# A change to a kernel

A Trainium2 kernel in raw Bass. Each change is traced through the code before it is run; then its result is given, and at the end why.

## The inputs

From the reference program:

~~~python
kernel_name = 'mk_adj_resnorm_d1_adj_r2_350559'
_drawn_inputs = setup_inputs
def setup_inputs(seed: int=0):
    np.random.seed(seed)
    _w = jnp.asarray
    def _rec_inputs():
        import jax
        import jax.numpy as jnp
        _gk = jax.random.key(seed)
        x = -0.006082 + 1.001 * jax.random.normal(jax.random.fold_in(_gk, 1), (32, 256, 64), jnp.float32)
        _a = jax.random.bernoulli(jax.random.fold_in(_gk, 2), 0.0078125, (32, 256, 256))
        _a = jnp.logical_or(_a, jnp.swapaxes(_a, -1, -2))
        _a = jnp.logical_or(_a, jnp.eye(256, dtype=bool))
        _af = _a.astype(jnp.float32)
        _af = _af * jax.random.uniform(jax.random.fold_in(_gk, 3), (32, 256, 256), jnp.float32, 0.05, 4.42607)
        adj = _af
        return (x, adj)
    x, adj = _rec_inputs()
    def _L0_gnn_setup():
        import jax, jax.numpy as jnp
        import numpy as np
        key = jax.random.key(seed)
        ks = jax.random.split(key, 6)
        B, N, F, H, O = (2, 256, 64, 192, 64)
        x = jax.random.normal(ks[0], (B, N, F), dtype=jnp.float32)
        adj = jax.random.normal(ks[1], (B, N, N), dtype=jnp.float32)
        W1 = jax.random.normal(ks[2], (2 * F, H), dtype=jnp.float32) * (1.0 / np.sqrt(2 * F))
        b1 = jax.random.normal(ks[3], (H,), dtype=jnp.float32) * 0.02
        W2 = jax.random.normal(ks[4], (H, O), dtype=jnp.float32) * (1.0 / np.sqrt(H))
        b2 = jax.random.normal(ks[5], (O,), dtype=jnp.float32) * 0.02
        return {'x': x, 'adj': adj, 'W1': W1, 'b1': b1, 'W2': W2, 'b2': b2}
    _L0_gnn_all = _L0_gnn_setup()
    _L0_gnn_in = {k: v for k, v in _L0_gnn_all.items() if k in ('W1', 'b1', 'W2', 'b2')}
    del _L0_gnn_all
    return {'x': x, 'adj': adj, 'L0_gnn_W1': _L0_gnn_in['W1'], 'L0_gnn_b1': _L0_gnn_in['b1'], 'L0_gnn_W2': _L0_gnn_in['W2'], 'L0_gnn_b2': _L0_gnn_in['b2']}
def setup_inputs(seed=0):
    import zlib
    import numpy as np
    out = dict(_drawn_inputs(seed))
    spreads = {}
    factors = {'L0_gnn_b1': 3.735}
    for name, (base, spread) in spreads.items():
        noise = np.random.default_rng([zlib.crc32(name.encode()), seed]).standard_normal(out[name].shape)
        drawn = base * np.exp(spread * noise) if base else spread * noise
        out[name] = jnp.asarray(drawn.astype(out[name].dtype))
    for name, factor in factors.items():
        out[name] = (out[name] * factor).astype(out[name].dtype)
    return out
~~~

## The kernel

This version passes the check below. Parts that the changes do not touch are left out, as marked.

~~~python
from contextlib import ExitStack
import numpy as np
import concourse.bass as bass
from concourse import mybir
ALU = mybir.AluOpType
ACT = mybir.ActivationFunctionType
F32 = mybir.dt.float32
BF16 = mybir.dt.bfloat16
F16 = mybir.dt.float16
I32 = mybir.dt.int32
AX = mybir.AxisListType
GRAPHS, N, F, H, O = 32, 256, 64, 192, 64
EPS = 1e-5
P = 128
NT = N // P
# ... lines 16 to 21 stand in the diff
START = [sum(CAPS[:s]) for s in range(len(CAPS))]
COLS = sum(CAPS)
BIG_SLOTS = len(CAPS) - NSMALL
def slots_given(rank):
    return sum(c > rank for c in CAPS)
UNITS = [
# ... lines 28 to 39 left out
NU = len(UNITS)
BANKS = 3
# ... lines 42 to 50 left out
NHOT = BIG_SLOTS + 1
GENERAL_STEPS = 7
CONSTS = {}
def constants():
    p = np.arange(P)[:, None]
    node = np.arange(TILES * P)[None, :] % N
# ... lines 57 to 64 stand in the diff
            np.repeat(MARK + BIG_SLOTS + np.arange(NSMALL), SMALL)[None, :], (P, NSMALL * SMALL)),
        marks=np.broadcast_to(MARK + np.arange(N)[None, :], (P, N)),
# ... lines 67 to 72 left out
    return np.ascontiguousarray(np.concatenate(list(parts.values()), axis=1).astype(np.float32))
class Pair:
    def __init__(self, i, offset, general=False):
        base = PAIRS if general else 0
        self.n = 2 * i + (offset + base)
        self.half = i + (offset + base) // 2
        self.side = offset % 2
        self.data = 2 * i + offset
        self.general = general
        self.i, self.offset = i, offset
    def follows(self, k):
        return not isinstance(self.n, int) or self.n >= k
    def next(self):
        return Pair(self.i, self.offset + 1, self.general)
    def prev(self):
        return Pair(self.i, self.offset - 1, self.general)
def build(nc, x, xT, adj, w1, b1, w2, b2, consts, out):
# ... lines 90 to 93 left out
    with ExitStack() as ctx:
        def sb(name, shape, dt=F32):
            return ctx.enter_context(nc.sbuf_tensor(name, shape, dt))
        def bank(name):
            return ctx.enter_context(nc.psum_tensor(name, [P, 512], F32))
        def sem(name):
            return ctx.enter_context(nc.semaphore(name))
        def both(name, shape, dt=F32):
            return [sb(f"{name}{s}", shape, dt) for s in range(2)]
        cst = sb("cst", [P, consts.shape[1]])
        def const(name):
# ... lines 105 to 111 stand in the diff
        ones = sb("ones", [P, P], BF16)
        small_marks = sb("small_marks", [P, NSMALL * SMALL], F16)
        w1a = sb("w1a", [F, H])
        w1b = sb("w1b", [F, H])
        w1ab = sb("w1ab", [F, H])
        w1n = sb("w1n", [F, H])
        b1m = sb("b1m", [P, 1])
# ... lines 119 to 154 stand in the diff
        st = both("st", [P, N])
        NTMP = 3
# ... lines 157 to 168 left out
        bx0, bx1, bx2, bx3 = (bank(f"bx{i}") for i in range(4))
        by = bank("by")
# ... lines 171 to 182 stand in the diff
        maskT_ready = sem("maskT_ready")
        maskT_copied = sem("maskT_copied")
# ... lines 185 to 200 stand in the diff
        shifted = sem("shifted")
        clamped, reduced = sem("clamped"), sem("reduced")
        added = sem("added")
        permT_ready, permT_copied = sem("permT_ready"), sem("permT_copied")
        y_ready, y_copied = sem("y_ready"), sem("y_copied")
        z_ready, z_added = sem("z_ready"), sem("z_added")
# ... lines 207 to 213 left out
        def general_loop(eng, body, after=None):
# ... lines 215 to 225 left out
        def _(eng):
            eng.dma_start(cst[:, :], consts[:, :]).then_inc(consts_loaded, 16)
            def load_adj(pair):
                if not pair.general and pair.follows(2):
                    eng.wait_ge(masks_ready, pair.n - 1)
                eng.dma_start(adj_sb[pair.side][:, :, :], adj_v[pair.data]).then_inc(adj_loaded[pair.side], 16)
            def load_xT(pair):
                if not pair.general and pair.follows(2):
                    eng.wait_ge(v_ready, 2 * (pair.n - 1))
# ... lines 235 to 251 stand in the diff
            load_x(Pair(0, 0))
            eng.dma_start(w1a[:, :], w1[0:F, :]).then_inc(weights_loaded, 16)
            eng.dma_start(w1b[:, :], w1[F:2 * F, :]).then_inc(weights_loaded, 16)
            for half in range(2):
                rows = slice(half * HT, half * HT + HT)
                eng.dma_start(b1t[rows, :], b1[P:H].rearrange("(h one) -> h one", one=1)).then_inc(weights_loaded, 16)
# ... lines 258 to 274 stand in the diff
            def general(pair):
# ... lines 276 to 284 left out
        def _(eng):
            def split_x(pair):
# ... lines 287 to 289 left out
                eng.tensor_tensor(xr[:, :, :], x_sb[pair.side][:, :, :], xh[:, :, :],
                                  ALU.subtract).then_inc(xr_ready, 1)
# ... lines 292 to 322 stand in the diff
            with eng.Fori(1, PAIRS // 2) as i:
                prepare(Pair(i, 0))
                prepare(Pair(i, 1))
            eng.wait_ge(over_added, PAIRS + 1)
            eng.tensor_copy(over_int[:, :], over_sum[:, :]).then_inc(over_all, 1)
            general_loop(eng, prepare)
# ... lines 329 to 339 stand in the diff
                    eng.wait_ge(xs_ready, pair.n)
                eng.copy(xh[:, :, :], x_sb[pair.side][:, :, :]).then_inc(xh_ready, 1)
            def middle_x(pair):
                eng.wait_ge(xr_ready, pair.n + 1)
                eng.copy(xm[:, :, :], xr[:, :, :]).then_inc(xm_ready, 1)
# ... lines 345 to 351 left out
            def copy_slots(pair):
                if not pair.general and pair.follows(1):
                    eng.wait_ge(hot_ready, NHOT * pair.n)
                for g, b in enumerate((bx0, bx1)):
# ... lines 356 to 371 stand in the diff
                    eng.wait_ge(u_ready, 2 * pair.n)
                eng.copy(xs[:, :], bx2[0:F, :]).then_inc(xs_copied, 1)
            def copy_u(pair):
                if not pair.general and pair.follows(2):
# ... lines 376 to 385 stand in the diff
                    eng.wait_ge(gathered, NU * (pair.n - 1))
# ... lines 387 to 396 stand in the diff
                    eng.wait_ge(z_ready, pair.n)
                eng.copy(permT[:, :, :].rearrange("p t n -> p (t n)"), bx3[:, :].bitcast(BF16)).then_inc(permT_copied, 1)
            def copy_y(pair):
                eng.wait_ge(y_ready, pair.n + 1)
                if pair.follows(1):
                    eng.wait_ge(z_ready, pair.n)
                eng.copy(y_sb[:, :, :].rearrange("p t o -> p (t o)"), by[:, 0:TILES * O]).then_inc(y_copied, 1)
            def deviation(pair):
                eng.wait_ge(moments_ready, 5 * (pair.n + 1))
                if pair.follows(1):
                    eng.wait_ge(rstd_ready, pair.n)
# ... lines 408 to 434 stand in the diff
            with eng.Fori(1, PAIRS // 2 - 1) as i:
                body(Pair(i, 0))
# ... lines 437 to 440 left out
            def general(pair):
                body(pair.prev(), finish=False)
                body(pair.next(), prepare=False)
            general_loop(eng, general)
# ... lines 445 to 453 stand in the diff
                    eng.matmul(bx0[:, c * P:c * P + P], deg16[pair.side][:, c:c + 1].to_broadcast([P, P]),
                               ident[:, :], start=True, stop=False)
                    last = eng.matmul(bx0[:, c * P:c * P + P], ones[0:1, :], tie_row[0:1, c * P:c * P + P],
                                      start=False, stop=True)
# ... lines 458 to 465 stand in the diff
                            last = eng.matmul(b[:, k * N:k * N + N], mask[pair.side][:, g * NT + t, k * P:k * P + P],
                                              perm[pair.side][:, g * NT + t, :], start=(t == 0), stop=(t == NT - 1))
                    last.then_inc(maskT_ready, 1)
# ... lines 469 to 492 left out
            def sort_x(pair):
                eng.wait_ge(xl_ready, pair.n + 1)
                eng.wait_ge(maskT_copied, 2 * pair.n + 2)
                steps = [(t, part) for t in range(NT) for part in (xh, xm, xl)]
                for g in range(2):
                    for s, (t, part) in enumerate(steps):
                        last = eng.matmul(bx2[0:F, g * N:g * N + N], part[:, g * NT + t, :],
                                          perm[pair.side][:, g * NT + t, :], start=(s == 0),
                                          stop=(s == len(steps) - 1))
                last.then_inc(xs_ready, 1)
            def hidden_u(pair):
                eng.wait_ge(xs_copied, pair.n + 1)
                eng.wait_ge(slots_copied, 2 * pair.n + 2)
                eng.matmul(bx0[:, :], w1ab[:, 0:P], xs[:, :], start=True, stop=True).then_inc(u_ready, 1)
                for g in range(2):
                    last = eng.matmul(bx1[g * HT:g * HT + HT, 0:N], w1ab[:, P:H], xs[:, g * N:g * N + N],
                                      start=True, stop=True, skip_group_check=True)
# ... lines 510 to 517 stand in the diff
                                      w1n[0:F, :], start=True, stop=True)
                last.then_inc(v_ready, 1)
# ... lines 520 to 526 stand in the diff
                        for t in range(NT):
                            at = (g * NT + r) * N + t * P
                            last = eng.transpose(to[:, at:at + P], perm[pair.side][:, g * NT + t, r * P:r * P + P],
                                                 ident[:, :])
                last.then_inc(permT_ready, 1)
            def project(pair):
                if pair.general:
# ... lines 534 to 550 stand in the diff
                eng.wait_ge(permT_copied, pair.n + 1)
                for g in range(2):
                    for t in range(NT):
                        at = TILES * O + (g * NT + t) * O
                        for r in range(NT):
                            last = eng.matmul(by[:, at:at + O], permT[:, g * NT + r, t * P:t * P + P],
# ... lines 557 to 563 stand in the diff
                            last = eng.matmul(b[:, g * n:g * n + n], part[side][:, g * NT + k, 0:P],
                                              selection(g * NT + k), start=(s == 0), stop=(s == len(steps) - 1))
                else:
                    for s, (k, part) in enumerate(steps):
                        for g in range(2):
                            last = eng.matmul(b[g * HT:g * HT + HT, 0:n], part[side][:, g * NT + k, P:H],
# ... lines 570 to 572 left out
            def gather(pair, unit):
                tile, s0, s1, _ = UNITS[unit]
                c0, n = unit_cols(unit)
                if unit == 0:
                    eng.wait_ge(vl_ready, 2 * (pair.n + 1))
                eng.wait_ge(hot_ready, NHOT * pair.n + min(s1, NHOT))
                if unit >= BANKS:
                    eng.wait_ge(shifted, NSHIFT * pair.n + SHIFTS_BEFORE[unit - BANKS + 1])
                else:
                    before_it = max(u for u in range(NU) if u % BANKS == unit)
                    if pair.follows(1):
                        eng.wait_ge(shifted, NSHIFT * (pair.n - 1) + SHIFTS_BEFORE[before_it + 1])
# ... lines 585 to 627 stand in the diff
            body(Pair(0, 1))
# ... lines 629 to 650 left out
        def _(eng):
            eng.memset(over_sum[:, :], 0.0).then_inc(over_added, 1)
            for half in range(2):
# ... lines 654 to 688 stand in the diff
                if pair.follows(2):
                    eng.wait_ge(y_ready, pair.n - 1)
                side = pair.side
                if pair.general:
                    eng.memset(sm[side][:, :, :], 0.0).then_inc(sums_started, 2)
                    eng.memset(st[side][:, :], 0.0).then_inc(sums_started, 1)
                    return
                eng.scalar_tensor_tensor(out=sm[side][:, :, :].rearrange("p g r -> p (g r)"),
                                         in0=um[side][:, :, :].rearrange("p g r -> p (g r)"), scalar=0.0,
                                         in1=bx3[:, :], op0=ALU.max, op1=ALU.mult).then_inc(sums_started, 1)
                for g in range(2):
                    rows = slice(g * HT, g * HT + HT)
                    eng.scalar_tensor_tensor(out=st[side][rows, :], in0=ut[side][rows, :], scalar=0.0,
                                             in1=bx3[rows, g * N:g * N + N], op0=ALU.max,
# ... lines 703 to 714 stand in the diff
                    if pair.follows(2):
                        eng.wait_ge(gathered, NU * (pair.n - 1))
# ... lines 717 to 739 left out
            def shift(pair, unit):
                tile = UNITS[unit][0]
                side = pair.side
                eng.wait_ge(gathered, NU * pair.n + unit + 1)
                b, to = ring[unit % BANKS], tmp[unit % NTMP]
                for first, slots in UNITS[unit][3]:
                    cap = CAPS[first]
                    if tile == "main":
                        u = um[side][:, :, 0:cap].unsqueeze(2).broadcast_to([P, 2, slots, cap])
                    else:
                        u = ut[side][:, 0:cap].unsqueeze(1).broadcast_to([P, slots, cap])
                    eng.tensor_tensor(views(pair, unit, (first, slots), to), views(pair, unit, (first, slots), b),
                                      u, ALU.add).then_inc(shifted, 1)
            def add(pair, unit):
# ... lines 754 to 761 left out
                for first, slots in UNITS[unit][3]:
# ... lines 763 to 780 left out
                    else:
                        part, to = small_sum[:, 0, :], sums[:, 0:SMALL]
# ... lines 783 to 787 left out
                    eng.tensor_tensor(to, to, part, ALU.add).then_inc(added, 1)
                    done += 1
            def normalise(pair):
                side = pair.side
# ... lines 792 to 798 stand in the diff
                eng.wait_ge(stats_ready, TILES * (pair.n + 1))
                eng.tensor_tensor(apart[:, :], stats[:, :, 1], stats[:, :, 4], ALU.subtract).then_inc(moments_ready, 1)
                eng.tensor_tensor(within[:, :], stats[:, :, 2], stats[:, :, 5], ALU.add).then_inc(moments_ready, 1)
# ... lines 802 to 808 left out
            def scale(pair):
# ... lines 810 to 815 left out
                for c in range(TILES):
                    last = eng.tensor_scalar(o_sb[side][:, c, :], z[:, c, :], mean[:, c:c + 1], rstd[:, c:c + 1],
                                             ALU.subtract, ALU.mult)
# ... lines 819 to 828 stand in the diff
                new = pair.next()
                old = pair.prev()
                shift(pair, 0)
                if prepare:
# ... lines 833 to 874 stand in the diff
            body(Pair(0, 1))
# ... lines 876 to 938 left out
~~~

## The check

Each version is built for the chip and then run in the instruction-level simulator with its race detector on. The run must end, and the outputs must be finite and agree with the reference within bounds. A version can fail by a data race, a semaphore race, a deadlock, NaN or inf, wrong values, a read of memory that it has not written, or a refusal by the build. The simulator fills memory that was never written with NaN and refuses most reads of bytes that still belong to an earlier tile.

## Change 1, to the kernel above

~~~diff
--- before.py
+++ after.py
@@ -16,6 +16,11 @@
 PAIRS = GRAPHS // 2
 HT = H - P
 TILES = 2 * NT
+X_CHUNKS = 4
+TOP = 13
+LEAST_BOUND = 2.0 ** -80
+EXPONENT = 0x7F800000
+BIAS, MANTISSA = 127, 23
 MARK = 2 * N
 SMALL, NSMALL = 16, 8
 CAPS = [256, 256, 256, 224, 184, 128, 88, 48, 48] + [SMALL] * NSMALL
@@ -57,8 +62,9 @@
     parts = dict(
         ident=np.eye(P),
         iota=np.broadcast_to(np.arange(N)[None, :], (P, N)),
+        signs=np.broadcast_to(2 * np.arange(N)[None, :] - (N - 1), (P, N)),
         tie_row=np.broadcast_to((N - 1 - node) / N, (P, 2 * N)),
-        tie_col=(N - 1 - (np.arange(TILES)[None, :] % NT * P + p)) / N,
+        neg_tie_col=-(N - 1 - (np.arange(TILES)[None, :] % NT * P + p)) / N,
         neg_given=np.broadcast_to([-slots_given(r) for r in range(N)] * 2, (P, 2 * N)),
         before=(p < np.arange(P)[None, :]) + MARK * np.eye(P),
         small_marks=np.broadcast_to(
@@ -105,7 +111,7 @@
             at, n = CONSTS[name]
             return cst[:, at:at + n]
         ident = sb("ident", [P, P], BF16)
-        iota = sb("iota", [P, N], BF16)
+        signs = sb("signs", [P, N], BF16)
         tie_row = sb("tie_row", [P, 2 * N], BF16)
         neg_given = sb("neg_given", [P, 2 * N], BF16)
         before = sb("before", [P, P], BF16)
@@ -119,36 +125,50 @@
         b1t = sb("b1t", [P, 1])
         w2m = sb("w2m", [P, O])
         w2t = sb("w2t", [P, 2, O])
-        b2r = sb("b2r", [1, O])
+        b2b = sb("b2b", [P, O])
+        ones32 = sb("ones32", [P, P])
+        x_all = sb("x_all", [P, X_CHUNKS, GRAPHS * N * F // P // X_CHUNKS])
+        x_max = sb("x_max", [P, X_CHUNKS])
+        x_max1 = sb("x_max1", [P, 1])
+        x_top = sb("x_top", [1, 1])
+        w_abs = sb("w_abs", [F, H])
+        w_top = sb("w_top", [P, 1])
+        bound = sb("bound", [P, 1])
+        bound1 = sb("bound1", [P, 1])
+        power = sb("power", [P, 1], I32)
+        up_bits = sb("up_bits", [P, 1], I32)
+        down = sb("down", [P, 1])
+        w1s = sb("w1s", [F, H])
+        b1ms, b1ts = sb("b1ms", [P, 1]), sb("b1ts", [P, 1])
+        w2ms, w2ts = sb("w2ms", [P, O]), sb("w2ts", [P, 2, O])
         adj_sb = both("adj_sb", [P, TILES, N])
         x_sb = both("x_sb", [P, TILES, F])
         xT_sb = both("xT_sb", [F, 2 * N])
         mask = both("mask", [P, TILES, N], BF16)
         deg = both("deg", [P, TILES])
         deg16 = both("deg16", [P, TILES], BF16)
-        key = sb("key", [P, TILES])
+        neg_key = sb("neg_key", [P, TILES])
         rank = sb("rank", [P, TILES])
         junk = sb("junk", [P, TILES, N], BF16)
+        junk2 = sb("junk2", [P, TILES, N], BF16)
         perm = both("perm", [P, TILES, N], BF16)
         permT = sb("permT", [P, TILES, N])
         maskT = sb("maskT", [P, TILES, N], BF16)
         slotT = sb("slotT", [P, TILES, N], F16)
         hot = both("hot", [P, TILES, COLS], BF16)
-        excess = sb("excess", [1, 2 * N])
         excess_junk = sb("excess_junk", [1, 2 * N])
         over = sb("over", [1, 1])
         over_sum = sb("over_sum", [1, 1])
         over_int = sb("over_int", [1, 1], I32)
-        deg_row = both("deg_row", [1, 2 * N])
+        xb = both("xb", [P, TILES, F])
+        db = sb("db", [P, TILES, F])
         xh = sb("xh", [P, TILES, F], BF16)
         xm = sb("xm", [P, TILES, F], BF16)
         xl = sb("xl", [P, TILES, F], BF16)
         xr = sb("xr", [P, TILES, F])
         xs = sb("xs", [F, 2 * N])
-        vr = sb("vr", [P, TILES, H])
-        vh = both("vh", [P, TILES, H], BF16)
-        vm = both("vm", [P, TILES, H], BF16)
-        vl = both("vl", [P, TILES, H], BF16)
+        vh = both("vh", [P, TILES, H], F16)
+        vl = both("vl", [P, TILES, H], F16)
         um = both("um", [P, 2, N])
         ut = both("ut", [P, N])
         sm = both("sm", [P, 2, N])
@@ -171,12 +191,16 @@
         ring = [bank(f"ring{i}") for i in range(BANKS)]
         consts_loaded, weights_loaded = sem("consts_loaded"), sem("weights_loaded")
         consts_ready, weights_ready = sem("consts_ready"), sem("weights_ready")
+        x_all_loaded = [sem(f"x_all_loaded{c}") for c in range(X_CHUNKS)]
+        scale_step = sem("scale_step")
+        w_sums_ready, x_turned, x_top_spread = sem("w_sums_ready"), sem("x_turned"), sem("x_top_spread")
         adj_loaded = [sem(f"adj_loaded{s}") for s in range(2)]
         x_loaded = [sem(f"x_loaded{s}") for s in range(2)]
         xT_loaded = [sem(f"xT_loaded{s}") for s in range(2)]
         stored = [sem(f"stored{s}") for s in range(2)]
         masks_ready = sem("masks_ready")
         degrees_ready = sem("degrees_ready")
+        degrees_copied = sem("degrees_copied")
         keys_ready = sem("keys_ready")
         ranks_ready = sem("ranks_ready")
         perm_ready = sem("perm_ready")
@@ -185,16 +209,15 @@
         slots_ready = sem("slots_ready")
         slots_copied = sem("slots_copied")
         excess_ready = sem("excess_ready")
-        excess_copied = sem("excess_copied")
         over_ready = sem("over_ready")
         over_added = sem("over_added")
-        deg_row_ready = sem("deg_row_ready")
+        db_ready, xb_ready = sem("db_ready"), sem("xb_ready")
         xh_ready, xr_ready = sem("xh_ready"), sem("xr_ready")
         xm_ready, xl_ready = sem("xm_ready"), sem("xl_ready")
         xs_ready, xs_copied = sem("xs_ready"), sem("xs_copied")
         u_ready, u_copied = sem("u_ready"), sem("u_copied")
         v_ready, vh_ready = sem("v_ready"), sem("vh_ready")
-        vr_ready, vm_ready, vl_ready = sem("vr_ready"), sem("vm_ready"), sem("vl_ready")
+        vl_ready = sem("vl_ready")
         sums_started = sem("sums_started")
         hot_ready = sem("hot_ready")
         gathered = sem("gathered")
@@ -235,17 +258,16 @@
                 eng.dma_start(xT_sb[pair.side][:, :], xT_v[pair.data]).then_inc(xT_loaded[pair.side], 16)
             def load_x(pair):
                 if not pair.general and pair.follows(2):
-                    eng.wait_ge(z_added, pair.n - 1)
+                    eng.wait_ge(xb_ready, pair.n - 1)
                 eng.dma_start(x_sb[pair.side][:, :, :], x_v[pair.data]).then_inc(x_loaded[pair.side], 16)
             def store(pair):
                 eng.wait_ge(normed, pair.n + 1)
                 eng.dma_start(out_v[pair.data], o_sb[pair.side][:, :, :]).then_inc(stored[pair.side], 16)
-            def body(pair, first=False, ahead=2):
-                if ahead == 2:
+            def body(pair, first=False, ahead=True):
+                if ahead:
                     load_adj(pair.next().next())
                     load_xT(pair.next().next())
-                if ahead >= 1:
-                    load_x(pair.next())
+                    load_x(pair.next().next())
                 if not first:
                     store(pair.prev())
             load_adj(Pair(0, 0))
@@ -258,17 +280,22 @@
                 eng.dma_start(w2t[rows, half, :], w2[P:H, :]).then_inc(weights_loaded, 16)
             eng.dma_start(b1m[:, :], b1[0:P].rearrange("(h one) -> h one", one=1)).then_inc(weights_loaded, 16)
             eng.dma_start(w2m[:, :], w2[0:P, :]).then_inc(weights_loaded, 16)
-            eng.dma_start(b2r[:, :], b2.rearrange("(one o) -> one o", one=1)).then_inc(weights_loaded, 16)
+            eng.dma_start(b2b[:, :], b2.rearrange("(one o) -> one o", one=1).broadcast_to([P, O])
+                          ).then_inc(weights_loaded, 16)
+            x_all_v = x.rearrange("g n f -> (g n f)").rearrange("(p c m) -> p c m", p=P, c=X_CHUNKS)
+            for c in range(X_CHUNKS):
+                eng.dma_start(x_all[:, c, :], x_all_v[:, c, :]).then_inc(x_all_loaded[c], 16)
             load_xT(Pair(0, 0))
             load_adj(Pair(0, 1))
             load_xT(Pair(0, 1))
+            load_x(Pair(0, 1))
             body(Pair(0, 0), first=True)
             body(Pair(0, 1))
             with eng.Fori(1, (PAIRS - 2) // 2) as i:
                 body(Pair(i, 0))
                 body(Pair(i, 1))
-            body(Pair(0, PAIRS - 2), ahead=1)
-            body(Pair(0, PAIRS - 1), ahead=0)
+            body(Pair(0, PAIRS - 2), ahead=False)
+            body(Pair(0, PAIRS - 1), ahead=False)
             store(Pair(0, PAIRS - 1))
             for side in range(2):
                 eng.wait_ge(stored[side], 16 * (PAIRS // 2))
@@ -292,31 +319,25 @@
                 eng.wait_ge(xm_ready, pair.n + 1)
                 eng.wait_ge(xr_ready, pair.n + 1)
                 eng.tensor_tensor(xl[:, :, :], xr[:, :, :], xm[:, :, :], ALU.subtract).then_inc(xl_ready, 1)
-            def row_of_degrees(pair):
-                eng.wait_ge(excess_copied, pair.n + 1)
+            def residual(pair):
+                eng.wait_ge(degrees_ready, TILES * (pair.n + 1))
+                eng.tensor_tensor(db[:, :, :], deg[pair.side][:, :].unsqueeze(2).broadcast_to([P, TILES, F]),
+                                  b2b[:, :].unsqueeze(1).broadcast_to([P, TILES, F]), ALU.mult).then_inc(db_ready, 1)
+                eng.wait_ge(db_ready, pair.n + 1)
                 if pair.follows(2):
-                    eng.wait_ge(y_ready, pair.n - 1)
-                if pair.general:
-                    eng.tensor_tensor(deg_row[pair.side][:, :], excess[:, :],
-                                      ones[0:1, 0:1].to_broadcast([1, 2 * N]), ALU.mult).then_inc(deg_row_ready, 1)
-                    return
-                eng.tensor_tensor(deg_row[pair.side][:, :], excess[:, :], neg_given[0:1, :],
-                                  ALU.subtract).then_inc(deg_row_ready, 1)
+                    eng.wait_ge(z_added, pair.n - 1)
+                eng.tensor_tensor(xb[pair.side][:, :, :], db[:, :, :], x_sb[pair.side][:, :, :],
+                                  ALU.add).then_inc(xb_ready, 1)
+            def count_over(pair):
                 eng.wait_ge(over_ready, pair.n + 1)
                 eng.wait_ge(over_added, pair.n + 1)
                 eng.tensor_tensor(over_sum[:, :], over_sum[:, :], over[:, :], ALU.add).then_inc(over_added, 1)
-            def split_v(pair, g):
-                eng.wait_ge(vm_ready, 2 * pair.n + g + 1)
-                if not pair.general and pair.follows(2):
-                    eng.wait_ge(gathered, NU * (pair.n - 1))
-                c = slice(g * NT, g * NT + NT)
-                eng.tensor_tensor(vl[pair.side][:, c, :], vr[:, c, :], vm[pair.side][:, c, :],
-                                  ALU.subtract).then_inc(vl_ready, 1)
             def prepare(pair):
                 split_x(pair)
-                row_of_degrees(pair)
-                split_v(pair, 0)
-                split_v(pair, 1)
+                residual(pair)
+                if not pair.general:
+                    count_over(pair)
+            eng.wait_ge(weights_loaded, 16 * 9)
             eng.wait_ge(consts_ready, 7)
             prepare(Pair(0, 0))
             prepare(Pair(0, 1))
@@ -329,11 +350,25 @@
         @block.scalar
         def _(eng):
             eng.wait_ge(consts_loaded, 16)
-            for to, name in ((ident, "ident"), (iota, "iota"), (tie_row, "tie_row"), (neg_given, "neg_given"),
+            for to, name in ((ident, "ident"), (signs, "signs"), (tie_row, "tie_row"), (neg_given, "neg_given"),
                              (before, "before"), (small_marks, "small_marks")):
                 eng.copy(to[:, :], const(name)).then_inc(consts_ready, 1)
-            eng.wait_ge(weights_loaded, 16 * 9)
-            eng.mul(w1n[:, :], w1b[:, :], -1.0).then_inc(weights_ready, 1)
+            def degrees(pair):
+                eng.wait_ge(masks_ready, pair.n + 1)
+                if pair.follows(2):
+                    eng.wait_ge(xb_ready, pair.n - 1)
+                for c in range(TILES):
+                    eng.activation(junk[:, c, :], mask[pair.side][:, c, :], ACT.Copy,
+                                   accum_out=deg[pair.side][:, c:c + 1]).then_inc(degrees_ready, 1)
+            def ranks(pair):
+                eng.wait_ge(keys_ready, pair.n + 1)
+                if pair.follows(1):
+                    eng.wait_ge(perm_ready, pair.n)
+                for c in range(TILES):
+                    g = c // NT
+                    last = eng.activation(junk2[:, c, :], bx0[:, g * N:g * N + N], ACT.Sign,
+                                          bias=neg_key[:, c:c + 1], accum_out=rank[:, c:c + 1])
+                last.then_inc(ranks_ready, 1)
             def high_x(pair):
                 eng.wait_ge(x_loaded[pair.side], 16 * (pair.half + 1))
                 if pair.follows(1):
@@ -356,16 +391,10 @@
                     eng.wait_ge(slots_ready, 2 * pair.n + g + 1)
                     eng.copy(slotT[:, g * NT:g * NT + NT, :].rearrange("p t r -> p (t r)"),
                              b[:, :]).then_inc(slots_copied, 1)
-            def copy_excess(pair):
+            def look_over(pair):
                 eng.wait_ge(excess_ready, pair.n + 1)
-                if pair.follows(1):
-                    eng.wait_ge(deg_row_ready, pair.n)
-                eng.copy(excess[:, :], bx3[0:1, :]).then_inc(excess_copied, 1)
-                if not pair.general:
-                    eng.wait_ge(excess_copied, pair.n + 1)
-                    eng.wait_ge(over_added, pair.n + 1)
-                    eng.activation(excess_junk[:, :], excess[:, :], ACT.Relu,
-                                   accum_out=over[:, :]).then_inc(over_ready, 1)
+                eng.wait_ge(over_added, pair.n + 1)
+                eng.activation(excess_junk[:, :], bx3[0:1, :], ACT.Relu, accum_out=over[:, :]).then_inc(over_ready, 1)
             def copy_xs(pair):
                 eng.wait_ge(xs_ready, pair.n + 1)
                 if pair.follows(1):
@@ -376,10 +405,10 @@
                     eng.wait_ge(shifted, NSHIFT * (pair.n - 1))
                 eng.wait_ge(u_ready, 2 * pair.n + 1)
                 eng.activation(um[pair.side][:, :, :].rearrange("p g r -> p (g r)"), bx0[:, :], ACT.Identity,
-                               bias=b1m[:, 0:1]).then_inc(u_copied, 1)
+                               bias=b1ms[:, 0:1]).then_inc(u_copied, 1)
                 eng.wait_ge(u_ready, 2 * pair.n + 2)
                 eng.activation(ut[pair.side][:, :], bx1[:, 0:N], ACT.Identity,
-                               bias=b1t[:, 0:1]).then_inc(u_copied, 1)
+                               bias=b1ts[:, 0:1]).then_inc(u_copied, 1)
             def high_v(pair, g):
                 eng.wait_ge(v_ready, 2 * pair.n + g + 1)
                 if not pair.general and pair.follows(2):
@@ -387,10 +416,6 @@
                 b = (bx2, bx1)[g]
                 eng.copy(vh[pair.side][:, g * NT:g * NT + NT, :].rearrange("p t h -> p (t h)"),
                          b[:, 0:NT * H]).then_inc(vh_ready, 1)
-            def middle_v(pair, g):
-                eng.wait_ge(vr_ready, 2 * pair.n + g + 1)
-                eng.copy(vm[pair.side][:, g * NT:g * NT + NT, :],
-                         vr[:, g * NT:g * NT + NT, :]).then_inc(vm_ready, 1)
             def copy_permT(pair):
                 eng.wait_ge(permT_ready, pair.n + 1)
                 if pair.follows(1):
@@ -408,27 +433,28 @@
                 eng.activation(std[:, :], spread[:, :], ACT.Sqrt, scale=1.0 / O,
                                bias=const("eps")).then_inc(std_ready, 1)
             def body(pair, prepare=True, finish=True):
-                if prepare:
-                    new = pair.next()
+                new, old = pair.next(), pair.prev()
                 if finish:
-                    old = pair.prev()
                     copy_permT(old)
+                if prepare:
+                    high_v(new, 0)
+                    high_v(new, 1)
+                    high_x(new)
+                    degrees(new)
+                    middle_x(new)
+                if finish:
                     copy_y(old)
                 if prepare:
-                    high_x(new)
-                    middle_x(new)
+                    ranks(new)
                     copy_maskT(new)
                 if finish:
                     deviation(old)
                 if prepare:
-                    copy_excess(new)
                     copy_slots(new)
+                    if not pair.general:
+                        look_over(new)
                     copy_xs(new)
                     copy_u(new)
-                    high_v(new, 0)
-                    high_v(new, 1)
-                    middle_v(new, 0)
-                    middle_v(new, 1)
             body(Pair(0, -1), finish=False)
             body(Pair(0, 0), finish=False)
             body(Pair(0, 1))
@@ -445,9 +471,14 @@
         @block.tensor
         def _(eng):
             eng.wait_ge(consts_ready, 7)
-            eng.wait_ge(weights_ready, 4)
+            eng.wait_ge(scale_step, X_CHUNKS + 1)
+            eng.matmul(ring[0][:, 0:H], ones32[0:F, :], w_abs[:, :], start=True, stop=True).then_inc(w_sums_ready, 1)
+            eng.wait_ge(scale_step, X_CHUNKS + 2)
+            eng.matmul(ring[1][0:1, 0:P], x_max1[:, :], const("ident"), start=True, stop=True).then_inc(x_turned, 1)
+            eng.wait_ge(scale_step, X_CHUNKS + 4)
+            eng.matmul(ring[2][:, 0:1], ones32[0:1, :], x_top[:, :], start=True, stop=True).then_inc(x_top_spread, 1)
             def keys(pair):
-                eng.wait_ge(degrees_ready, 2 * (pair.n + 1))
+                eng.wait_ge(degrees_copied, 2 * (pair.n + 1))
                 if pair.follows(1):
                     eng.wait_ge(u_copied, 2 * pair.n)
                 for c in range(TILES):
@@ -458,8 +489,7 @@
                 last.then_inc(keys_ready, 1)
             def turn_masks(pair):
                 eng.wait_ge(perm_ready, pair.n + 1)
-                if pair.follows(1):
-                    eng.wait_ge(vr_ready, 2 * pair.n)
+                eng.wait_ge(vl_ready, 2 * (pair.n + 1))
                 for g, b in enumerate((bx1, bx2)):
                     for k in range(NT):
                         for t in range(NT):
@@ -510,8 +540,10 @@
                 last.then_inc(u_ready, 1)
             def hidden_v(pair, g):
                 eng.wait_ge(xT_loaded[pair.side], 16 * (pair.half + 1))
-                if g == 1:
-                    eng.wait_ge(u_copied, 2 * pair.n + 2)
+                if not pair.follows(1):
+                    eng.wait_ge(weights_ready, 9)
+                if pair.follows(1):
+                    eng.wait_ge(u_copied, 2 * pair.n)
                 b = (bx2, bx1)[g]
                 for t in range(NT):
                     last = eng.matmul(b[:, t * H:t * H + H], xT_sb[pair.side][:, (g * NT + t) * P:(g * NT + t + 1) * P],
@@ -520,7 +552,8 @@
             def turn_perm(pair, next_started=True):
                 eng.wait_ge(perm_ready, pair.n + 1)
                 eng.wait_ge(sums_started, 3 * (pair.n + (2 if next_started else 1)))
-                eng.wait_ge(excess_copied, pair.n + (2 if next_started else 1))
+                if not pair.general:
+                    eng.wait_ge(over_ready, pair.n + (2 if next_started else 1))
                 to = bx3[:, :].bitcast(BF16)
                 for g in range(2):
                     for r in range(NT):
@@ -534,17 +567,14 @@
                     eng.wait_ge(general_step, (pair.data + 1) * (N * GENERAL_STEPS))
                 else:
                     eng.wait_ge(added, NADD * (pair.n + 1))
-                eng.wait_ge(deg_row_ready, pair.n + 1)
                 if pair.follows(1):
                     eng.wait_ge(z_added, pair.n)
                 for g in range(2):
                     for r in range(NT):
                         to = by[:, (g * NT + r) * O:(g * NT + r + 1) * O]
                         cols = slice(r * P, r * P + P)
-                        eng.matmul(to, sm[pair.side][:, g, cols], w2m[:, :], start=True, stop=False)
-                        eng.matmul(to, st[pair.side][:, cols], w2t[:, g, :], start=False, stop=False)
-                        last = eng.matmul(to, deg_row[pair.side][0:1, g * N + r * P:g * N + r * P + P], b2r[:, :],
-                                          start=False, stop=True)
+                        eng.matmul(to, sm[pair.side][:, g, cols], w2ms[:, :], start=True, stop=False)
+                        last = eng.matmul(to, st[pair.side][:, cols], w2ts[:, g, :], start=False, stop=True)
                 last.then_inc(y_ready, 1)
             def unsort_y(pair):
                 eng.wait_ge(y_copied, pair.n + 1)
@@ -557,7 +587,7 @@
                                               y_sb[:, g * NT + r, :], start=(r == 0), stop=(r == NT - 1))
                 last.then_inc(z_ready, 1)
             def gather_into(side, b, tile, selection, n):
-                steps = [(k, part) for k in range(NT) for part in (vh, vm, vl)]
+                steps = [(k, part) for k in range(NT) for part in (vh, vl)]
                 if tile == "main":
                     for g in range(2):
                         for s, (k, part) in enumerate(steps):
@@ -585,43 +615,45 @@
                 b = ring[unit % BANKS]
                 gather_into(pair.side, b, tile, lambda c: hot[pair.side][:, c, c0:c0 + n], n).then_inc(gathered, 1)
             def prepare_all(pair):
+                hidden_v(pair, 0)
+                hidden_v(pair, 1)
                 keys(pair)
                 turn_masks(pair)
                 excesses(pair)
+                sort_x(pair)
                 number_slots(pair)
-                sort_x(pair)
                 hidden_u(pair)
-                hidden_v(pair, 0)
-                hidden_v(pair, 1)
             def body(pair, prepare=True, finish=True):
                 new = pair.next()
                 old = pair.prev()
                 gather(pair, 0)
+                if finish:
+                    turn_perm(old)
+                if prepare:
+                    hidden_v(new, 0)
+                    hidden_v(new, 1)
                 gather(pair, 1)
                 if finish:
-                    turn_perm(old)
                     project(old)
+                gather(pair, 2)
                 if prepare:
                     keys(new)
-                gather(pair, 2)
                 gather(pair, 3)
                 if finish:
                     unsort_y(old)
+                gather(pair, 4)
                 if prepare:
                     turn_masks(new)
                     excesses(new)
-                gather(pair, 4)
-                if prepare:
+                gather(pair, 5)
+                if prepare:
+                    sort_x(new)
                     number_slots(new)
-                    sort_x(new)
-                gather(pair, 5)
+                gather(pair, 6)
+                gather(pair, 7)
                 if prepare:
                     hidden_u(new)
-                    hidden_v(new, 0)
-                gather(pair, 6)
-                if prepare:
-                    hidden_v(new, 1)
-                for unit in range(7, NU):
+                for unit in range(8, NU):
                     gather(pair, unit)
             prepare_all(Pair(0, 0))
             body(Pair(0, 0), finish=False)
@@ -654,35 +686,68 @@
                 other = slice((1 - half) * HT, (2 - half) * HT)
                 eng.memset(w2t[other, half, :], 0.0).then_inc(weights_ready, 1)
             eng.memset(ones[:, :], 1.0).then_inc(consts_ready, 1)
-            eng.wait_ge(weights_loaded, 16 * 9)
-            eng.tensor_tensor(w1ab[:, :], w1a[:, :], w1b[:, :], ALU.add).then_inc(weights_ready, 1)
+            eng.memset(ones32[:, :], 1.0).then_inc(weights_ready, 1)
             eng.wait_ge(consts_ready, 7)
             def masks(pair):
                 eng.wait_ge(adj_loaded[pair.side], 16 * (pair.half + 1))
                 if pair.follows(2):
                     eng.wait_ge(excess_ready, pair.n - 1)
-                for c in range(TILES):
-                    last = eng.tensor_scalar(mask[pair.side][:, c, :], adj_sb[pair.side][:, c, :], 0.0, None,
-                                             ALU.is_gt, ALU.add, accum_out=deg[pair.side][:, c:c + 1])
-                last.then_inc(masks_ready, 1)
-                eng.wait_ge(masks_ready, pair.n + 1)
-                eng.tensor_copy(deg16[pair.side][:, :], deg[pair.side][:, :]).then_inc(degrees_ready, 1)
-                eng.tensor_tensor(key[:, :], deg[pair.side][:, :], const("tie_col"),
-                                  ALU.add).then_inc(degrees_ready, 1)
-            def ranks(pair):
-                eng.wait_ge(keys_ready, pair.n + 1)
-                for c in range(TILES):
-                    g = c // NT
-                    last = eng.tensor_scalar(junk[:, c, :], bx0[:, g * N:g * N + N], key[:, c:c + 1], None,
-                                             ALU.is_gt, ALU.add, accum_out=rank[:, c:c + 1])
-                last.then_inc(ranks_ready, 1)
+                eng.tensor_scalar(mask[pair.side][:, :, :], adj_sb[pair.side][:, :, :], 0.0, None,
+                                  ALU.is_gt).then_inc(masks_ready, 1)
+            def degree_keys(pair):
+                eng.wait_ge(degrees_ready, TILES * (pair.n + 1))
+                eng.tensor_copy(deg16[pair.side][:, :], deg[pair.side][:, :]).then_inc(degrees_copied, 1)
+                if pair.follows(1):
+                    eng.wait_ge(ranks_ready, pair.n)
+                eng.scalar_tensor_tensor(out=neg_key[:, :], in0=deg[pair.side][:, :], scalar=-1.0,
+                                         in1=const("neg_tie_col"), op0=ALU.mult,
+                                         op1=ALU.add).then_inc(degrees_copied, 1)
+            def permutation(pair):
                 eng.wait_ge(ranks_ready, pair.n + 1)
                 if pair.follows(2):
                     eng.wait_ge(permT_ready, pair.n - 1)
                 for c in range(TILES):
-                    last = eng.tensor_scalar(perm[pair.side][:, c, :], iota[:, :], rank[:, c:c + 1], None,
+                    last = eng.tensor_scalar(perm[pair.side][:, c, :], signs[:, :], rank[:, c:c + 1], None,
                                              ALU.is_equal)
                 last.then_inc(perm_ready, 1)
+            def scale_weights():
+                eng.wait_ge(weights_loaded, 16 * 9)
+                eng.scalar_tensor_tensor(out=w_abs[:, :], in0=w1b[:, :], scalar=-1.0, in1=w1b[:, :],
+                                         op0=ALU.mult, op1=ALU.max).then_inc(scale_step, 1)
+                for c in range(X_CHUNKS):
+                    eng.wait_ge(x_all_loaded[c], 16)
+                    eng.tensor_reduce(x_max[:, c:c + 1], x_all[:, c, :], AX.X, ALU.max,
+                                      apply_absolute_value=True).then_inc(scale_step, 1)
+                eng.wait_ge(scale_step, X_CHUNKS + 1)
+                eng.tensor_reduce(x_max1[:, :], x_max[:, :], AX.X, ALU.max).then_inc(scale_step, 1)
+                eng.wait_ge(w_sums_ready, 1)
+                eng.tensor_reduce(w_top[:, :], ring[0][:, 0:H], AX.X, ALU.max).then_inc(scale_step, 1)
+                eng.wait_ge(x_turned, 1)
+                eng.tensor_reduce(x_top[:, :], ring[1][0:1, 0:P], AX.X, ALU.max).then_inc(scale_step, 1)
+                eng.wait_ge(x_top_spread, 1)
+                eng.wait_ge(scale_step, X_CHUNKS + 4)
+                eng.tensor_tensor(bound[:, :], ring[2][:, 0:1], w_top[:, :], ALU.mult).then_inc(scale_step, 1)
+                eng.wait_ge(scale_step, X_CHUNKS + 5)
+                eng.tensor_scalar(bound1[:, :], bound[:, :], LEAST_BOUND, None, ALU.max).then_inc(scale_step, 1)
+                eng.wait_ge(scale_step, X_CHUNKS + 6)
+                eng.tensor_scalar(power[:, :], bound1[:, :].bitcast(I32), EXPONENT, None,
+                                  ALU.bitwise_and).then_inc(scale_step, 1)
+                eng.wait_ge(scale_step, X_CHUNKS + 7)
+                eng.tensor_scalar(up_bits[:, :], power[:, :], -1.0, float((2 * BIAS + TOP - 1) << MANTISSA),
+                                  ALU.mult, ALU.add).then_inc(scale_step, 1)
+                eng.tensor_scalar(down[:, :], power[:, :].bitcast(F32), 2.0 ** (1 - TOP), None,
+                                  ALU.mult).then_inc(scale_step, 1)
+                eng.tensor_tensor(w1s[:, :], w1a[:, :], w1b[:, :], ALU.add).then_inc(scale_step, 1)
+                eng.wait_ge(scale_step, X_CHUNKS + 10)
+                up = up_bits[:, :].bitcast(F32)
+                eng.tensor_scalar(w1n[:, :], w1b[:, :], up[0:F, :], -1.0, ALU.mult, ALU.mult
+                                  ).then_inc(weights_ready, 1)
+                eng.tensor_scalar(w1ab[:, :], w1s[:, :], up[0:F, :], None, ALU.mult).then_inc(weights_ready, 1)
+                eng.tensor_scalar(b1ms[:, :], b1m[:, :], up, None, ALU.mult).then_inc(weights_ready, 1)
+                eng.tensor_scalar(b1ts[:, :], b1t[:, :], up, None, ALU.mult).then_inc(weights_ready, 1)
+                eng.wait_ge(weights_ready, 2)
+                eng.tensor_scalar(w2ms[:, :], w2m[:, :], down[:, 0:1], None, ALU.mult).then_inc(weights_ready, 1)
+                eng.tensor_scalar(w2ts[:, :, :], w2t[:, :, :], down[:, 0:1], None, ALU.mult).then_inc(weights_ready, 1)
             def start_sums(pair):
                 eng.wait_ge(u_copied, 2 * (pair.n + 1))
                 eng.wait_ge(excess_ready, pair.n + 1)
@@ -703,12 +768,12 @@
                                              op1=ALU.mult).then_inc(sums_started, 1)
             def rest_v(pair, g):
                 eng.wait_ge(vh_ready, 2 * pair.n + g + 1)
-                if pair.follows(1):
-                    eng.wait_ge(vl_ready, 2 * pair.n)
+                if not pair.general and pair.follows(2):
+                    eng.wait_ge(gathered, NU * (pair.n - 1))
                 c = slice(g * NT, g * NT + NT)
-                eng.tensor_tensor(vr[:, c, :].rearrange("p t h -> p (t h)"), (bx2, bx1)[g][:, 0:NT * H],
+                eng.tensor_tensor(vl[pair.side][:, c, :].rearrange("p t h -> p (t h)"), (bx2, bx1)[g][:, 0:NT * H],
                                   vh[pair.side][:, c, :].rearrange("p t h -> p (t h)"),
-                                  ALU.subtract).then_inc(vr_ready, 1)
+                                  ALU.subtract).then_inc(vl_ready, 1)
             def selections(pair, first, last):
                 if first == 0:
                     eng.wait_ge(slots_copied, 2 * (pair.n + 1))
@@ -792,7 +857,7 @@
                 eng.wait_ge(z_ready, pair.n + 1)
                 zf = z[:, :, :].rearrange("p t o -> p (t o)")
                 eng.tensor_tensor(zf, by[:, TILES * O:2 * TILES * O],
-                                  x_sb[side][:, :, :].rearrange("p t f -> p (t f)"), ALU.add).then_inc(z_added, 1)
+                                  xb[side][:, :, :].rearrange("p t f -> p (t f)"), ALU.add).then_inc(z_added, 1)
                 eng.wait_ge(z_added, pair.n + 1)
                 for c in range(TILES):
                     eng.bn_stats(stats[:, c, :], z[:, c, :]).then_inc(stats_ready, 1)
@@ -819,10 +884,13 @@
                 last.then_inc(normed, 1)
             def prepare_all(pair):
                 masks(pair)
-                ranks(pair)
-                start_sums(pair)
+                if not pair.follows(1):
+                    scale_weights()
                 rest_v(pair, 0)
                 rest_v(pair, 1)
+                degree_keys(pair)
+                permutation(pair)
+                start_sums(pair)
                 if not pair.general:
                     selections(pair, 0, NHOT)
             def body(pair, prepare=True, finish=True):
@@ -833,42 +901,44 @@
                     masks(new)
                 shift(pair, 1)
                 add(pair, 0)
+                if prepare:
+                    rest_v(new, 0)
+                    rest_v(new, 1)
                 shift(pair, 2)
-                if prepare:
-                    ranks(new)
                 add(pair, 1)
+                if prepare:
+                    degree_keys(new)
                 shift(pair, 3)
                 add(pair, 2)
                 shift(pair, 4)
+                if prepare:
+                    permutation(new)
                 add(pair, 3)
                 if finish:
                     normalise(old)
                 shift(pair, 5)
                 add(pair, 4)
+                shift(pair, 6)
+                add(pair, 5)
                 if finish:
                     scale(old)
-                shift(pair, 6)
-                add(pair, 5)
-                if prepare:
-                    start_sums(new)
-                    rest_v(new, 0)
                 shift(pair, 7)
                 add(pair, 6)
                 if prepare:
-                    rest_v(new, 1)
-                    selections(new, 0, 1)
+                    selections(new, 0, 2)
                 shift(pair, 8)
                 add(pair, 7)
                 if prepare:
-                    selections(new, 1, 3)
+                    start_sums(new)
+                    selections(new, 2, 4)
                 shift(pair, 9)
                 add(pair, 8)
                 if prepare:
-                    selections(new, 3, 5)
+                    selections(new, 4, 7)
                 shift(pair, 10)
                 add(pair, 9)
                 if prepare:
-                    selections(new, 5, NHOT)
+                    selections(new, 7, NHOT)
                 add(pair, 10)
             prepare_all(Pair(0, 0))
             body(Pair(0, 0), finish=False)
~~~

### Trace

1. Hunks in order.
   - Constants: `X_CHUNKS`, `TOP`, and others; `signs` beside `iota`, `neg_tie_col` for `tie_col`.
   - Buffers: `x_all`, the scale chain, `xb`, `db`, `junk2`; `vh`/`vl` become F16; `vm`, `vr`, `excess`, `deg_row` go.
   - Semaphores: `scale_step`, `w_sums_ready`, `x_turned`, `x_top_spread`, `degrees_copied`, `db_ready`, `xb_ready` added.
   - Sync: x loads run two pairs ahead, `b2b` is broadcast, four `x_all` loads.
   - GpSimd: `residual`, `count_over`.
   - Scalar: `degrees`, `ranks`, `look_over`, reordered body.
   - Tensor: three scale matmuls on `ring[0..2]`, `hidden_v` moved early, no b2 matmul, new order.
   - Vector: `scale_weights`, `degree_keys`, `permutation`, new order.

2. Scale counts. `scale_step`: `w_abs` 1, four `x_max` to 5, `x_max1` 6, `w_top` 7, `x_top` 8, `bound` 9, `bound1` 10, `power` 11, `up_bits` 12, `down` 13, `w1s` 14. The waits are X+1=5, X+2=6, X+4=8, X+5=9, X+6=10, X+7=11, X+10=14, and each names its producer. `weights_ready`: two `w2t` memsets, `ones32` 3, `w1n`/`w1ab`/`b1ms`/`b1ts` 7, `w2ms`/`w2ts` 9, equal to tensor's `wait_ge(weights_ready, 9)`. Is `ones32` written before the first matmul? Its memset precedes `w_abs` on the Vector queue, which the Trainium skill's PSUM page calls strict FIFO, and tensor waits for 5.

3. Scale arithmetic. `bound` is max|x| times the largest column sum of |w1b|, roughly 5 x 6 = 30, so e=131. `up_bits` = (266-131)<<23 = 135<<23, float 2^8. The additive 266<<23 exceeds int32, but it enters as a float immediate and the result fits. At the floor 2^-80, e=47 gives 219, still legal. `down` = 2^4 * 2^-12 = 2^-8, so up*down=1. |v| stays below 2^13, inside F16; `vh`+`vl` carry about 22 bits. u is scaled by `w1ab` and `b1ms`/`b1ts`, and w2 is divided, so the relu commutes. Correct numerically.

4. Operands. `bound` reads one PSUM input and one SBUF input. `rest_v` likewise. The masked AND is a raw-bit operation. The three matmul shapes are [64,128]x[64,192], [128,1]x[128,128], [1,128]x[1,1]. GpSimd's `db`/`xb` touch SBUF only. `gather_into` pairs F16 `vh` with BF16 `hot`; the Trainium skill does not say that two 16-bit formats may not be mixed, so a small build doubt remains.

5. Ranks by sign. `bx0` holds deg + tie exactly (tie is a multiple of 1/256), and `neg_key` its exact negative. The self term gives 0; r greater and 255-r smaller nodes sum to 2r-255. `signs` is 2n-255, odd integers up to 255, exact in bf16. `is_equal` selects the right rank. `rank` reuse is held by `perm_ready, pair.n`, `neg_key` reuse by `ranks_ready, pair.n`.

6. Degrees. `deg[side]` is read by deg16/neg_key and by `db`. Could pair n overwrite it early? `degrees` waits `xb_ready >= n-1`, which covers GpSimd for n-2; the Vector reads are covered because ACT's `ranks(n-2)` waited for keys, which waited for `degrees_copied`. Keys wait for 2(n+1), both increments.

7. Residual. `b2b` is the ninth weights load and GpSimd waits 16*9. `db_ready` orders the RAW on the Q7 cores. `xb` reuse waits `z_added >= n-1`. Degree times b2 is now unsorted, matching `x_sb`'s node layout, and `unsort_y` puts the rest in the same order. `load_x(n)` waits `xb_ready >= n-1`: `xh` and `xr` read before that `xb`, so all readers of n-2 are done.

8. Early `hidden_v`. It writes bx2 and bx1 while pair n-1 may still own them? `wait_ge(u_copied, 2 * pair.n)` follows copy_xs (bx2) and both copy_u reads on ACT. `turn_masks` then overwrites them after `vl_ready, 2*(n+1)`, when both ACT and Vector have read. `vh` and `vl` reuse is guarded by `gathered, NU*(n-1)`, and unit 0 waits `vl_ready`. Pair 0 instead waits for weights; ring banks pass to gather(0,0) after `vl_ready`, which Vector reaches after its scale reads.

9. bx3 without the copy. Can `look_over` on ACT collide with `start_sums` on Vector? `start_sums` waits `u_copied`, after look_over on ACT. `turn_perm` waits `over_ready` n+2 and `sums_started`. Excesses of the next pair follow keys, which wait for u_copied of this pair, after look_over on ACT, and turn_masks, which waits for `perm_ready` of the next pair, raised on Vector after this pair's start_sums, so pair 1 is safe too. The unprinted body of `excesses` cannot name the removed `excess_copied` usefully; that ordering does not depend on it.

10. Start-up order. Vector masks, scale, then rest_v; tensor performs three matmuls, then hidden_v(0) after 9; ACT starts with high_v(0,0), whose v_ready follows. Then degrees, degree_keys, keys, ranks, permutation, turn_masks, maskT, sort_x, number_slots, copies, hidden_u. No engine waits on its own later work.

11. Middle body, pair n.
    - Tensor: gather0, turn_perm(old), hidden_v(new), gather1, project, gather2, keys(new).
    - Vector: shift0, masks, shift1, add0, rest_v, shift2, add1, degree_keys, before shift3; keys precede gather3, so this fits.
    - gather4 needs shift1; permutation comes before shift5, whose gather5 sits behind turn_masks.
    - gather6 sits behind sort_x and number_slots, which need maskT and xl, not shift6.
    - deviation follows copy_maskT and needs normalise, placed before shift5; scale follows shift6.
    - hidden_u after gather7 needs slots and xs copies, all issued on ACT after deviation. start_sums follows shift8 and needs u_copied.
    
    GpSimd's residual(new) waits for z_added of pair n-1's predecessor, already normalised. No cycle.

12. Last trips. Sync's loop reaches body(PAIRS-3), loading PAIRS-1; the final two load nothing. Selections 0-2, 2-4, 4-7, 7-NHOT cover ten. The general path skips look_over, count_over and the over_ready wait alike; its other lines are left out. Space: `x_all` adds 16 KiB against about 12 KiB of removed buffers; a total cannot be formed from unseen lines, but the growth is small.

13. No fault closes into a failure. The riskiest new access is early `hidden_v` into bx1/bx2, closed by `eng.wait_ge(u_copied, 2 * pair.n)` and `eng.wait_ge(vl_ready, 2 * (pair.n + 1))`. The residual doubts are the mixed 16-bit matmul and unseen general lines. The forecast is a pass.

Verdict before the run: it passes the check (chance of passing: 77 in 100).

### Result

The version failed with a data race.

~~~text
RaceCondition: Single-core race (core 0)
READ(xb1) without proper synchronization with prior op WRITE(xb1) which is Pool instruction #84, but this READ is only synchronized with Pool instructions through #82.
Prior Instruction I-301 :  PL TensorTensor wait:S[z_added]>=R[Pool_tmp_265] out=[dt.float32@xb1_set:[[256, 128], [1, 256]]] in=[dt.float32@db_set:[[256, 128], [1, 256]], dt.float32@x_sb1_set:[[256, 128], [1, 256]]] op=AluOpType.add  update:S[xb_ready]++1
Current Instruction I-3696 : DVE TensorTensor wait:S[z_ready]>=16 out=[dt.float32@z_set:[[256, 128], [1, 256]]] in=[dt.float32@by_set+256:[[512, 128], [1, 256]], dt.float32@xb1_set:[[256, 128], [1, 256]]] op=AluOpType.add  update:S[z_added]++1
~~~

## Trying a fix

The message sets Pool instruction #84, the `xb_ready` add that writes `xb1`, against the DVE add in `normalise`, which reads it behind `z_ready>=16`: pair 15, side 1. The read is covered only through Pool #82, likely the `xl` subtraction, since `db` and `xb` follow it. `z_ready` comes from `unsort_y`, which never reads `xb`. Earlier pairs are covered by accident: `degrees(n+2)` waits `xb_ready` n+1 and `degree_keys` waits on ACT; for pair 14, `sort_x(15)` waits on a later Pool `xl`. Pair 15 has no successor. The line at fault is the changed operand `xb[side]`, which replaced DMA-loaded `x_sb[side]`. The reader must wait for its own pair's `xb_ready`. A wait there serves every pair; a wait on another engine would cover this one only indirectly. No other printed read of `xb` exists.

~~~diff
--- before.py
+++ after.py
@@ -856,4 +856,5 @@
                 side = pair.side
                 eng.wait_ge(z_ready, pair.n + 1)
+                eng.wait_ge(xb_ready, pair.n + 1)
                 zf = z[:, :, :].rearrange("p t o -> p (t o)")
                 eng.tensor_tensor(zf, by[:, TILES * O:2 * TILES * O],
~~~

`residual` raises `xb_ready` once per pair, general pairs included, so `pair.n + 1` names the write being read. No cycle appears: `residual(n)` needs degrees of n and `z_added >= n - 1`, both ahead of `normalise(n)`. Later increments follow the counted ones on the Pool queue. No space is added. What remains is a fault hidden behind this late stop, in the tail, the left-out general lines or the numerical comparison; a pass is the likelier end. Chance of passing: 86 in 100.

The patched version passed the check.

The run confirms that the added wait removes the race and that the build and values stand; the patched version was not run on a chip. It cures the fault: `xb_ready` reaches `pair.n + 1` only through the write that the reader needs. No printed part of the change is given up, and no other printed line reads `xb` or needs the wait. The run does not show separately how general pairs fare.

## Why change 1 failed

Engines synchronise only through semaphores, by the Trainium skill's architecture page, so a Vector read of a Pool result needs a semaphore path from that write, through its own increment or one ordered after it. Before the change the residual came from `x_sb`, whose load was covered by `high_x` waiting for `x_loaded` ahead of the work that ends in `z_ready`. A chip lacks the new order too; stale bytes are possible there, though a whole body normally separates the two.

The trace in hindsight. Step 7 failed. It closed `xb` on reuse ("`xb` reuse waits `z_added >= n-1`") and on layout, and never asked what orders the Pool write before `normalise` reads it. Searching the diff for `xb_ready` shows waits only in `load_x` and `degrees`, both at `pair.n - 1`, so each covers the pair two before its own and never that same pair. `project` also lost its `deg_row_ready` wait on Pool.

Step 9 took `turn_perm` at "`over_ready` n+2", leaving out the other arm of `2 if next_started else 1`; step 12's last trip looked at loads and selections only.

Step 11 is also wrong in saying that `residual(new)` waits for the predecessor of pair n-1: for new = n+1 the wait is `z_added >= n`, met by `normalise` of pair n-1. No cycle follows. Step 12's 16 KiB and 12 KiB are right, but it omitted `xb`, `db`, `junk2` and the weight copies, so growth was understated; the patched version still passed. Step 13's "No fault closes into a failure" is false as well: it named `hidden_v` as the riskiest new access and passed over the new read of `xb`.

To carry over. When a read moves to a buffer produced by another engine, find the wait that covers that same pair's write, separately from the reuse wait. Test it on the last pair, where protection borrowed from the next pair's work disappears.
